# A change to a kernel

A Trainium2 kernel in raw Bass for eight cores. Each change is traced through the code before it is run; then its result is given, and at the end why.

## The inputs

From the reference program:

~~~python
kernel_name = 'mk_seq_postln_d1_jaxref_2048_fbcebd'
def setup_inputs(seed: int = 0):
    np.random.seed(seed)
    _w = jnp.asarray
    def _L0_attn_setup():
        import jax, jax.numpy as jnp
        import numpy as np
        D_MODEL = 2048
        N_HEADS = 16
        HEAD_DIM = D_MODEL // N_HEADS
        NEG_BIG = -1e+30
        key = jax.random.key(seed)
        ks = jax.random.split(key, 9)
        B, T = (2, 2048)
        s_in = 1.0 / np.sqrt(D_MODEL)
        s_hd = 1.0 / np.sqrt(D_MODEL)
        return {'q_input': jax.random.normal(ks[0], (B, T, D_MODEL), dtype=jnp.float32), 'Wq': jax.random.normal(ks[1], (D_MODEL, D_MODEL), dtype=jnp.float32) * s_in, 'bq': jnp.zeros((D_MODEL,), dtype=jnp.float32), 'Wk': jax.random.normal(ks[2], (HEAD_DIM, D_MODEL), dtype=jnp.float32) * s_in, 'bk': jnp.zeros((HEAD_DIM,), dtype=jnp.float32), 'Wv': jax.random.normal(ks[3], (HEAD_DIM, D_MODEL), dtype=jnp.float32) * s_in, 'bv': jnp.zeros((HEAD_DIM,), dtype=jnp.float32), 'Wo': jax.random.normal(ks[4], (D_MODEL, D_MODEL), dtype=jnp.float32) * s_hd, 'bo': jnp.zeros((D_MODEL,), dtype=jnp.float32)}
    _L0_attn_in = _L0_attn_setup()
    def _L0_ffn_setup():
        import jax, jax.numpy as jnp
        import numpy as np
        B, S, D, H = (4, 2048, 2048, 8192)
        def fwht(x):
            orig_shape = x.shape
            n = orig_shape[-1]
            x = x.reshape(-1, n)
            h = 1
            while h < n:
                xb = x.reshape(-1, n // (2 * h), 2, h)
                a = xb[:, :, 0, :]
                b = xb[:, :, 1, :]
                x = jnp.stack([a + b, a - b], axis=2).reshape(-1, n)
                h *= 2
            scale = jnp.asarray(1.0 / np.sqrt(n), dtype=x.dtype)
            return (x * scale).reshape(orig_shape)
        key = jax.random.key(seed)
        kx, k1, k2, k3 = jax.random.split(key, 4)
        x = jax.random.normal(kx, (B, S, D), dtype=jnp.float32)
        W1 = jax.random.normal(k1, (H, D), dtype=jnp.float32) * (1.0 / np.sqrt(D))
        W2 = jax.random.normal(k2, (D, H), dtype=jnp.float32) * (1.0 / np.sqrt(H))
        W3 = jax.random.normal(k3, (H, D), dtype=jnp.float32) * (1.0 / np.sqrt(D))
        return {'x': x, 'W1': W1, 'W2': W2, 'W3': W3}
    _L0_ffn_in = _L0_ffn_setup()
    _d = {
        "L0_attn_q_input": _L0_attn_in["q_input"],
        "L0_attn_Wq": _L0_attn_in["Wq"],
        "L0_attn_bq": _L0_attn_in["bq"],
        "L0_attn_Wk": _L0_attn_in["Wk"],
        "L0_attn_bk": _L0_attn_in["bk"],
        "L0_attn_Wv": _L0_attn_in["Wv"],
        "L0_attn_bv": _L0_attn_in["bv"],
        "L0_attn_Wo": _L0_attn_in["Wo"],
        "L0_attn_bo": _L0_attn_in["bo"],
        "L0_ffn_W1": _L0_ffn_in["W1"],
        "L0_ffn_W2": _L0_ffn_in["W2"],
        "L0_ffn_W3": _L0_ffn_in["W3"],
    }
    _x0 = _d["L0_attn_q_input"]
    _d["L0_attn_q_input"] = jax.random.normal(jax.random.fold_in(jax.random.key(seed), 1), (2, 4096, 2048), dtype=_x0.dtype)
    del _x0
    return _d
~~~

## The kernel

This version passes the check below. Parts that the changes do not touch are left out, as marked.

~~~python
import contextlib
import numpy as np
import ml_dtypes
import concourse.bass as bass
import concourse.mybir as mybir
from concourse.alu_op_type import AluOpType as ALU
from concourse.bass_utils import run_bass_kernel_spmd
F32 = mybir.dt.float32
BF16 = mybir.dt.bfloat16
U8 = mybir.dt.uint8
AF = mybir.ActivationFunctionType
AX = mybir.AxisListType
B, T, D, HN, HD, HF = 2, 4096, 2048, 16, 128, 8192
DC = D // 128
J = 8
NG = 4
SC = float(1.0 / np.sqrt(128.0))
FW = float(1.0 / np.sqrt(8192.0))
NEG = -1.0e30
EPS_LN = 1.0e-5
def build_program():
    nc = bass.Bass("TRN2", target_bir_lowering=False)
    XBT = nc.dram_tensor("XBT", [D, T], BF16, kind="ExternalInput")
    XW = nc.dram_tensor("XW", [128, DC * 1536], BF16, kind="ExternalInput")
    XOWN = nc.dram_tensor("XOWN", [1024, D], F32, kind="ExternalInput")
    WQH = nc.dram_tensor("WQH", [12, 128, DC * 128], BF16, kind="ExternalInput")
    WKS = nc.dram_tensor("WKS", [128, DC * 128], BF16, kind="ExternalInput")
    WVS = nc.dram_tensor("WVS", [128, DC * 128], BF16, kind="ExternalInput")
    WOS = nc.dram_tensor("WOS", [4, 128, 16 * 512], BF16, kind="ExternalInput")
    W1S = nc.dram_tensor("W1S", [64, 128, DC * 128], BF16, kind="ExternalInput")
    W3S = nc.dram_tensor("W3S", [64, 128, DC * 128], BF16, kind="ExternalInput")
    W2S = nc.dram_tensor("W2S", [4, 32, 128, 1024], BF16, kind="ExternalInput")
    BQC = nc.dram_tensor("BQC", [128, 16], F32, kind="ExternalInput")
    BKC = nc.dram_tensor("BKC", [128, 1], F32, kind="ExternalInput")
    BVR = nc.dram_tensor("BVR", [128, 128], F32, kind="ExternalInput")
    BOR = nc.dram_tensor("BOR", [128, D], F32, kind="ExternalInput")
    CONSTI = nc.dram_tensor("CONSTI", [128, 384], BF16, kind="ExternalInput")
    MASKI = nc.dram_tensor("MASKI", [128, 128], F32, kind="ExternalInput")
    EPSI = nc.dram_tensor("EPSI", [128, 2], F32, kind="ExternalInput")
    OUT = nc.dram_tensor("OUT", [J, 128, D], F32, kind="ExternalOutput")
    HIDD = nc.dram_tensor("HIDD", [2, 128, 64, 512], BF16)
    stack = contextlib.ExitStack()
    with stack:
        ent = stack.enter_context
        def sem(name):
            return ent(nc.semaphore(name))
        GA = ent(nc.sbuf_tensor("GA", [128, 209920], U8))
        CB = ent(nc.sbuf_tensor("CB", [128, 384], BF16))
        BQ = ent(nc.sbuf_tensor("BQ", [128, 16], F32))
        BK = ent(nc.sbuf_tensor("BK", [128, 1], F32))
        BVB = ent(nc.sbuf_tensor("BVB", [128, 128], F32))
        RS = ent(nc.sbuf_tensor("RS", [128, 16], F32))
        LNS = ent(nc.sbuf_tensor("LNS", [128, 256], F32))
        EPSB = ent(nc.sbuf_tensor("EPSB", [128, 2], F32))
        PS = ent(nc.psum_tensor("PS", [128, 4096], F32))
        pb = [PS[:, i * 512:i * 512 + 512] for i in range(8)]
        dCB = sem("dCB")
        dMask = sem("dMask")
# ... lines 59 to 68 left out
        dR = [sem("dR%d" % i) for i in range(8)]
# ... lines 70 to 80 left out
        tQK = sem("tQK")
        tAV = sem("tAV")
# ... lines 83 to 87 left out
        tH = sem("tH")
        tS2 = sem("tS2")
        tW2 = sem("tW2")
        tDend = sem("tDend")
        vQ = sem("vQ")
        vV = sem("vV")
        vMask = sem("vMask")
        vInit = sem("vInit")
        vSum = sem("vSum")
        vRec = sem("vRec")
        vAN = sem("vAN")
        vAT = sem("vAT")
        vO = sem("vO")
        vBN = sem("vBN")
# ... lines 102 to 113 left out
        sE = sem("sE")
# ... lines 115 to 117 left out
        sSil = sem("sSil")
        sHid = sem("sHid")
        sH2 = sem("sH2")
        sLn2 = sem("sLn2")
        sRs2 = sem("sRs2")
        sNM2 = sem("sNM2")
        pBO = sem("pBO")
        pNM = sem("pNM")
        block = ent(nc.Block())
        GB = GA.bitcast(BF16)
        GF = GA.bitcast(F32)
        def vb(off, n):
            return GB[:, off // 2: off // 2 + n]
        def vf(off, n):
            return GF[:, off // 4: off // 4 + n]
        O_R = 0
        O_WO = 65536
        O_B = 131072
        O_C = 163840
        O_KT = 163840
        O_VP = 172032
        O_MASK = 180736
        O_PB = 181248
        O_PD = 187392
        O_AN = 191488
        O_BO = 197632
        O_XTM = 205824
        O_E = 196608
        O_XTB = 0
        O_WK = 49152
        O_WQ = 57344
        O_XW = 81920
        R = vf(O_R, J * D)
        kT = vb(O_KT, 4096)
        VW = 136
        vP = vb(O_VP, 32 * VW)
        vP3 = vP.rearrange("p (s x) -> p s x", x=VW)
        maskP = vf(O_MASK, 128)
        pbuf = [vb(O_PB + i * 1024, 512) for i in range(6)]
        pdiag = [vb(O_PD + i * 1024, 512) for i in range(4)]
        attn = [vb(O_AN + i * 1024, 512) for i in range(2)]
        bo = vf(O_BO, 2048)
        x1tm = vb(O_XTM, 2048)
        qT4 = vb(O_B, DC * 1024).rearrange("p (k h x) -> p k h x", k=J, h=HN)
        attnT4 = qT4
        x1T4 = qT4
        woB = [vb(O_WO + i * 16384, 8192) for i in range(4)]
        hid = vb(O_WO, 64 * 512)
        wkB = vb(O_WK, 2048)
        wvB = vb(O_WK + 4096, 2048)
        xtb = [vb(O_XTB + i * 16384, 8192) for i in (1, 2, 0)]
        wqh = [vb(O_WQ + i * 4096, 2048) for i in range(6)]
        xw3 = vb(O_XW, DC * 1536).rearrange("p (c x) -> p c x", c=DC)
        w1b = [vb(O_C + i * 4096, 2048) for i in range(2)]
        w3b = [vb(O_C + 8192 + i * 4096, 2048) for i in range(2)]
        silu = [vf(O_C + 16384 + i * 2048, 512) for i in range(2)]
        hbuf = [vb(O_C + 20480 + i * 1024, 512) for i in range(2)]
# ... lines 175 to 179 left out
        NHIN = 20
        hin = [vb(o, 1024) for o in
               [O_E + i * 2048 for i in range(4)] + [O_B + 16384 + i * 2048 for i in range(8)]
               + [O_C + i * 2048 for i in range(8)]]
        IDN = CB[:, 0:128]
        H128 = CB[:, 128:256]
        H64x2 = CB[:, 256:384]
        NU = J * NG
        def n_exp(k, g):
            return NG * 4 * (k * (k + 1) // 2) + g * 4 * (k + 1)
        def n_full(k, g):
            return n_exp(k, g) - 4 * (k * NG + g)
        tiles = [(k, g, it) for k in range(J) for g in range(NG) for it in range(4 * (k + 1))]
        NT = len(tiles)
        def score_bank(n):
            return (0, 1, 7)[n % 3]
        def p_tile(k, g, it):
            if it < 4 * k:
                return pbuf[(n_full(k, g) + it) % 6]
            return pdiag[it - 4 * k]
        def cols(k, it):
            return slice(max(0, it - 4 * k) * 32, 128)
        def av_bank(u):
            return 2 + 2 * (u % 2)
        units = ([(0, 0), (1, 0), (0, 1), (1, 1)] + [(t, th) for t in range(2, 62) for th in range(2)]
                 + [(62, 0), (63, 0), (62, 1), (63, 1)])
        def g_bank(n):
            return (2, 4, 0, 6)[n % 4]
        def kv_at(blk, v, i):
            t = 1 + 7 * (blk - 6) + 3 * v
            return t + (3 * i // 64 if v else 3 * i // 16)
        def o_from(k):
            return 23 + 79 * k
        def o_at(k, i):
            if k == J - 2 and i >= 48:
                return NT
            return o_from(k) + (72 if k == J - 2 else 54) * i // 64 + i // 16
        def rstd_at(k):
            return o_from(k) + 61
        def norm_at(k):
            return o_from(k) + 64
        def xt_at(k, c4):
            return o_from(k) + 67 + 2 * c4
        def turn_at(u):
            return 3 if u < 2 * NG else 5
        def q_bank(h):
            return 2 * h if h < 4 else 2 * (h % 2)
        def k_bank(blk):
            return 6 if blk >= 6 else 4 + 2 * (blk % 2)
        def v_bank(blk):
            return 6 if blk >= 6 else 5 + 2 * (blk % 2)
        def row_stats(k):
            return LNS[:, k * 32:k * 32 + 32]
        def s2_bank(i):
            return (1, 0, 7, 6)[i % 4]
        def heads(t):
            return t.rearrange("p (h x) -> p h x", h=4)
        def tensor(e):
            def mm(out, lhsT, rhs, start, stop, tp=None):
                if tp is None:
                    return e.matmul(out, lhsT, rhs, start=start, stop=stop,
                                    skip_group_check=True)
                return e.matmul(out, lhsT, rhs, start=start, stop=stop,
                                skip_group_check=True, tile_position=tp)
            def q_mm(h, c, w):
                for th in range(2):
                    m = mm(pb[q_bank(h) + th][:], w, xw3[:, c, th * 512:th * 512 + 512],
                           c == 0, c == DC - 1)
                if c == DC - 1:
                    m.then_inc(tQ, 1)
            def q_head(h):
                e.wait_ge(dWQH[(h - 4) % 6], 16 * ((h - 4) // 6 + 1))
                e.wait_ge(sQ, h - 3 if h < 6 else h - 1)
                e.wait_ge(vQ, h - 3 if h < 6 else h - 1)
                for c in range(DC):
                    q_mm(h, c, wqh[(h - 4) % 6][:, c * 128:c * 128 + 128])
            def k_mm(blk, c):
                m = mm(pb[k_bank(blk)][:], wkB[:, c * 128:c * 128 + 128],
                       xtb[blk % 3][:, c * 512:c * 512 + 512], c == 0, c == DC - 1)
                if c == DC - 1:
                    m.then_inc(tK, 1)
            def v_mm(blk, i):
                kt, c = i // 16, i % 16
                m = mm(pb[v_bank(blk)][:, kt * 128:kt * 128 + 128],
                       xtb[blk % 3][:, c * 512 + kt * 128:c * 512 + kt * 128 + 128],
                       wvB[:, c * 128:c * 128 + 128], c == 0, c == DC - 1)
                if i == 63:
                    m.then_inc(tV, 1)
# ... lines 268 to 295 left out
            def turn(u):
                e.wait_ge(vAN, u + 1)
                for j in range(4):
                    m = mm(pb[av_bank(u)][:, j * 128:j * 128 + 128],
                           attn[u % 2][:, j * 128:j * 128 + 128], IDN, True, True)
                m.then_inc(tAT, 1)
            def av(k, g, it):
                u = k * NG + g
                nn = n_exp(k, g) + it
                if it == 0 and u >= 2:
                    e.wait_ge(vAT, u - 1)
                if it == 0 and g == 0:
                    e.wait_ge(vV, k + 1)
                e.wait_ge(sE, nn + 1)
                for j in range(4):
                    o = av_bank(u) * 512 + j * 256
                    m = mm(PS[:, o:o + 129], p_tile(k, g, it)[:, j * 128:j * 128 + 128],
                           vP3[:, it, 0:129], it == 0 and j % 2 == 0, it == 4 * k + 3)
                m.then_inc(tAV, 1)
            def o_mm(k, i, bank):
                oc, h = i // 16, i % 16
                if i == 0:
                    e.wait_ge(vAT, NG * (k + 1))
                if h == 0 and k == 0:
                    e.wait_ge(dWO[oc], 16)
                m = mm(pb[bank][:], attnT4[:, k, h, :],
                       woB[oc][:, h * 512:h * 512 + 512], h == 0, h == HN - 1)
                if h == HN - 1:
                    m.then_inc(tO, 1)
            def x1_turn(k, c4, bank):
                if c4 == 0:
                    e.wait_ge(vNM, k + 1)
                for ci in range(4):
                    c = c4 * 4 + ci
                    m = mm(pb[bank][:, ci * 128:ci * 128 + 128], x1tm[:, c * 128:c * 128 + 128], IDN,
                           True, True)
                m.then_inc(tXT, 1)
            def beside(nn):
                for blk in (6, 7):
                    for c in range(16):
                        if kv_at(blk, 0, c) == nn:
                            if c == 0:
                                e.wait_ge(dXTB[blk % 3], 48)
                                if blk == 6:
                                    e.wait_ge(sK, 6)
                                else:
                                    e.wait_ge(vV, 7)
                            k_mm(blk, c)
                    for i in range(64):
                        if kv_at(blk, 1, i) == nn:
                            if i == 0:
                                e.wait_ge(sK, blk + 1)
                            v_mm(blk, i)
                for k in range(J - 1):
                    for i in range(64):
                        if o_at(k, i) == nn:
                            if i == 0 and k == 0:
                                e.wait_ge(vV, 8)
                            elif i == 0:
                                e.wait_ge(vXT, 4 * k)
                            elif i % 16 == 0:
                                e.wait_ge(vO, 4 * k + i // 16)
                            o_mm(k, i, 6)
                    for c4 in range(4):
                        if k < J - 2 and xt_at(k, c4) == nn:
                            if c4 == 0:
                                e.wait_ge(vO, 4 * k + 4)
                            else:
                                e.wait_ge(vXT, 4 * k + c4)
                            x1_turn(k, c4, 6)
            e.wait_ge(dCB, 16)
            e.wait_ge(vInit, 2)
            e.wait_ge(sQ, 16)
            e.wait_ge(vQ, 16)
            for k in range(J):
                for g in range(NG):
                    u = k * NG + g
                    for it in range(4 * (k + 1)):
                        nn = n_exp(k, g) + it
                        if g == 0 and it == 0:
                            e.wait_ge(sK, k + 1)
                        if nn == 2:
                            e.wait_ge(vV, 6)
                        if nn >= 3:
                            e.wait_ge(sE, nn - 2)
                        cs = cols(k, it)
                        mm(heads(pb[score_bank(nn)])[:, :, cs], kT[:, it * 128:it * 128 + 128],
                           qT4[:, k, 4 * g:4 * g + 4, cs], True, True).then_inc(tQK, 1)
                        if nn >= 2:
                            av(*tiles[nn - 2])
                        if it == turn_at(u) and u > 0:
                            turn(u - 1)
                        beside(nn)
            av(*tiles[NT - 2])
            av(*tiles[NT - 1])
            beside(NT)
            turn(NU - 1)
            for i in range(64):
# ... lines 394 to 399 left out
                o_mm(7, i, bank)
            def chain(n, w, bank):
                th = units[n][1]
                for c in range(DC):
                    m = mm(pb[bank][:], w[:, c * 128:c * 128 + 128],
                           x1T4[:, 4 * th:4 * th + 4, c, :], c == 0, c == DC - 1)
                return m
            def h128(n):
                e.wait_ge(vHM, n + 1)
                mm(pb[g_bank(n)][:], H128, hbuf[n % 2], True, True).then_inc(tH, 1)
            for n in range(128):
                tau, th = units[n]
# ... lines 412 to 417 left out
                else:
                    e.wait_ge(sHid, n - 3)
                e.wait_ge(dW1[tau % 2], 16 * (tau // 2 + 1))
                chain(n, w1b[tau % 2], g_bank(n)).then_inc(tG, 1)
                if n == 1:
                    e.wait_ge(vO, 32)
# ... lines 424 to 429 left out
                if n >= 4:
                    e.wait_ge(vHM, n - 3)
                e.wait_ge(dW3[tau % 2], 16 * (tau // 2 + 1))
                chain(n, w3b[tau % 2], g_bank(n) + 1).then_inc(tL, 1)
            def stage2(tg, m):
                i = 64 * tg + m
# ... lines 436 to 448 left out
                mm(pb[s2_bank(i)][:], H64x2, hin[i // 2 % NHIN][:, i % 2 * 512:i % 2 * 512 + 512],
                   True, True).then_inc(tS2, 1)
            def down(ps_, m, tt):
                tg, pair = ps_ // 4, 32 * ps_ + m // 2
                if ps_ % 4 == 0 and tt == 0:
                    i = 64 * tg + m
                    if i % 2 == 0:
                        e.wait_ge(sH2, i // 2 + 1)
                    else:
                        e.wait_ge(vH2, i // 2 + 1)
                e.wait_ge(dW2[pair % NW2], 16 * (pair // NW2 + 1))
                if m == 0 and ps_ > 0:
                    e.wait_ge(vD, 4 * (ps_ - 1) + tt + 1)
                o = (m % 2) * 512
                d = mm(pb[2 + tt][:], hid[:, m * 512 + tt * 128:m * 512 + tt * 128 + 128],
                       w2b[pair % NW2][:, o:o + 512], m == 0, m == 63)
                if tt == 3 and m % 2 == 1:
                    d.then_inc(tW2, 1)
                elif m == 63:
                    d.then_inc(tDend, 1)
# ... lines 469 to 498 left out
                    stage2(ps_ // 4, 63)
                for tt in range(4):
                    for m in range(64 - last, 64):
                        down(ps_, m, tt)
        def vector(e):
            e.memset(vP3[:, :, 128:129], 1.0).then_inc(vInit, 1)
            e.memset(vb(O_PD, 4 * 512), 0.0).then_inc(vInit, 1)
            def q_out(h):
                e.wait_ge(tQ, h + 1)
                e.tensor_scalar_add(qT4[:, 4:8, h, :], heads(pb[q_bank(h) + 1]),
                                    BQ[:, h:h + 1]).then_inc(vQ, 1)
            def v_out(blk):
                e.wait_ge(tV, blk + 1)
                e.tensor_add(vP3[:, 4 * blk:4 * blk + 4, 0:128], heads(pb[v_bank(blk)]),
                             BVB[:].unsqueeze(1).to_broadcast([128, 4, 128])).then_inc(vV, 1)
            e.wait_ge(dBQ, 16)
# ... lines 515 to 525 left out
            def divide(u):
                ps = PS[:, av_bank(u) * 512:av_bank(u) * 512 + 1024].rearrange("p (h x) -> p h x", h=4)
                rs = RS[:, (u % 2) * 8:(u % 2) * 8 + 4]
                rec = RS[:, (u % 2) * 8 + 4:(u % 2) * 8 + 8]
                e.wait_ge(tAV, n_exp(*divmod(u + 1, NG)))
                e.tensor_scalar_add(rs, ps[:, :, 128], 1e-30).then_inc(vSum, 1)
                e.wait_ge(vSum, u + 1)
                e.reciprocal(rec, rs).then_inc(vRec, 1)
                e.wait_ge(vRec, u + 1)
                if u >= 2:
                    e.wait_ge(tAT, u - 1)
                e.tensor_mul(heads(attn[u % 2]), ps[:, :, 0:128],
                             rec.unsqueeze(2).to_broadcast([128, 4, 128])).then_inc(vAN, 1)
            def turned(u):
                k, g = u // NG, u % NG
                e.wait_ge(tAT, u + 1)
                e.tensor_copy(attnT4[:, k, 4 * g:4 * g + 4, :],
                              heads(pb[av_bank(u)])).then_inc(vAT, 1)
            def o_out(k, oc, bank):
                r = R[:, k * 2048 + oc * 512:k * 2048 + oc * 512 + 512]
                st = row_stats(k)
                if oc == 0:
                    e.wait_ge(pBO, k + 1)
                e.wait_ge(tO, 4 * k + oc + 1)
                e.tensor_add(r, pb[bank][:], r).then_inc(vO, 1)
                e.wait_ge(vO, 4 * k + oc + 1)
                e.bn_stats(st[:, oc * 6:oc * 6 + 6], r).then_inc(vBN, 1)
                if oc == 3:
                    e.wait_ge(vBN, 4 * k + 4)
                    e.bn_aggr(st[:, 24:26], st[:, 0:24]).then_inc(vAggr, 1)
            def norm(k):
                st = row_stats(k)
                e.wait_ge(sRs, k + 1)
                e.wait_ge(tXT, 4 * k)
                e.tensor_scalar(x1tm, R[:, k * 2048:k * 2048 + 2048], st[:, 24:25], st[:, 27:28],
                                op0=ALU.subtract, op1=ALU.mult).then_inc(vNM, 1)
            def x1_turned(k, c4, bank):
                e.wait_ge(tXT, 4 * k + c4 + 1)
                e.tensor_copy(x1T4[:, k, c4 * 4:c4 * 4 + 4, :], heads(pb[bank])).then_inc(vXT, 1)
            def beside(nn):
                for blk in (6, 7):
                    if kv_at(blk, 1, 63) == nn:
                        v_out(blk)
                for k in range(J - 1):
                    for oc in range(4):
                        if o_at(k, 16 * oc + 15) == nn:
                            o_out(k, oc, 6)
                    if k < J - 2 and norm_at(k) == nn:
                        norm(k)
                    for c4 in range(4):
                        if k < J - 2 and xt_at(k, c4) == nn:
                            x1_turned(k, c4, 6)
            e.wait_ge(dMask, 16)
            mask3 = maskP.rearrange("p (h x) -> p h x", h=4)
            for k in range(J):
                for g in range(NG):
                    u = k * NG + g
                    for it in range(4 * (k + 1)):
                        nn = n_exp(k, g) + it
                        if it >= 4 * k:
                            q4 = it - 4 * k
                            e.wait_ge(tQK, nn + 1)
                            b = heads(pb[score_bank(nn)])[:, :, q4 * 32:q4 * 32 + 32]
                            e.tensor_add(b, b, mask3).then_inc(vMask, 1)
                        if it == 1 and u > 0:
                            divide(u - 1)
                        if it == turn_at(u) and u > 0:
                            turned(u - 1)
                        beside(nn)
            divide(NU - 1)
            turned(NU - 1)
            o_out(6, 3, 6)
            norm(6)
            for oc in range(3):
                o_out(7, oc, (0, 1, 7, 6)[oc])
# ... lines 601 to 604 left out
            for n in range(128):
# ... lines 606 to 611 left out
                e.wait_ge(tL, n + 1)
                e.tensor_mul(hbuf[n % 2], silu[n % 2], pb[g_bank(n) + 1][:]).then_inc(vHM, 1)
            def s2_out(i):
                m = i % 64
                e.wait_ge(tS2, i + 1)
                e.tensor_copy(hid[:, m * 512:m * 512 + 512], pb[s2_bank(i)][:]).then_inc(vH2, 1)
            def quarter(ps_, tt):
                k, dq = 4 * (ps_ // 4) + tt, ps_ % 4
                if tt < 3:
                    e.wait_ge(tDend, 3 * ps_ + tt + 1)
                else:
                    e.wait_ge(tW2, 32 * (ps_ + 1))
                r = R[:, k * 2048 + dq * 512:k * 2048 + dq * 512 + 512]
                e.wait_ge(pNM, k + 1)
                e.tensor_add(r, pb[2 + tt][:], r).then_inc(vD, 1)
                e.wait_ge(vD, 4 * ps_ + tt + 1)
                e.bn_stats(row_stats(k)[:, dq * 6:dq * 6 + 6], r).then_inc(vBN2, 1)
            def normalise(k):
                st = row_stats(k)
                x = R[:, k * 2048 + 1024:k * 2048 + 2048]
                e.wait_ge(vBN2, 16 * (k // 4) + 12 + k % 4 + 1)
                e.bn_aggr(st[:, 24:26], st[:, 0:24]).then_inc(vAggr2, 1)
                e.wait_ge(sRs2, k + 1)
                e.wait_ge(vAggr2, k + 1)
                e.tensor_scalar(st[:, 28:29], st[:, 24:25], st[:, 27:28], -1.0,
                                op0=ALU.mult, op1=ALU.mult).then_inc(vNB2, 1)
                e.tensor_scalar(x, x, st[:, 24:25], st[:, 27:28],
                                op0=ALU.subtract, op1=ALU.mult).then_inc(vNM2, 1)
            for i in range(1, 64, 2):
                s2_out(i)
# ... lines 642 to 654 left out
                    quarter(ps_, tt)
                    if ps_ == 7:
                        normalise(4 + tt)
        def scalar(e):
            def q_out(h):
                e.wait_ge(tQ, h + 1)
                e.activation(qT4[:, 0:4, h, :], heads(pb[q_bank(h)]), AF.Identity,
                             bias=BQ[:, h:h + 1]).then_inc(sQ, 1)
            def k_out(blk):
                e.wait_ge(tK, blk + 1)
                e.activation(kT[:, blk * 512:blk * 512 + 512], pb[k_bank(blk)][:], AF.Identity,
                             bias=BK[:]).then_inc(sK, 1)
            e.wait_ge(dBQ, 16)
# ... lines 668 to 672 left out
                q_out(7 + blk)
            q_out(11)
            k_out(4)
            for h in (12, 13, 14, 15):
                q_out(h)
            k_out(5)
            full = [n_exp(k, g) + it for k in range(J) for g in range(NG) for it in range(4 * k)]
            def full_at(f):
                return full[f]
            def rstd(k):
                st = row_stats(k)
                e.wait_ge(vAggr, k + 1)
                e.activation(st[:, 26:27], st[:, 25:26], AF.Ln, bias=EPSB[:, 1:2]).then_inc(sLn, 1)
                e.wait_ge(sLn, k + 1)
                e.activation(st[:, 27:28], st[:, 26:27], AF.Exp, scale=-0.5).then_inc(sRs, 1)
            def x1_turned(k, c4, bank):
                e.wait_ge(tXT, 4 * k + c4 + 1)
                e.copy(x1T4[:, k, c4 * 4:c4 * 4 + 4, :], heads(pb[bank])).then_inc(sXT, 1)
            nmask = 0
            e.wait_ge(vInit, 2)
            e.wait_ge(dEPS, 16)
            for k in range(J):
                for g in range(NG):
                    u = k * NG + g
                    for it in range(4 * (k + 1)):
                        nn = n_exp(k, g) + it
                        if it >= 4 * k:
                            nmask += 1
                            e.wait_ge(vMask, nmask)
                            if u >= 1:
                                e.wait_ge(tAV, n_exp(k, g) - 4 + it - 4 * k + 1)
                        else:
                            e.wait_ge(tQK, nn + 1)
                            f = n_full(k, g) + it
                            if f >= 6:
                                e.wait_ge(tAV, full_at(f - 6) + 1)
                        cs = cols(k, it)
                        e.activation(heads(p_tile(k, g, it))[:, :, cs],
                                     heads(pb[score_bank(nn)])[:, :, cs], AF.Exp,
                                     scale=SC).then_inc(sE, 1)
                        for blk in (6, 7):
                            if kv_at(blk, 0, 15) == nn:
                                k_out(blk)
                        for kn in range(J - 2):
                            if rstd_at(kn) == nn:
                                rstd(kn)
            rstd(6)
# ... lines 720 to 722 left out
            def hid_out(n):
                e.wait_ge(tH, n + 1)
                if n >= 4:
                    e.wait_ge(dHst[n % 4], 16 * (n // 4))
                e.activation(hst[n % 4], pb[g_bank(n)][:], AF.Identity, scale=FW).then_inc(sHid, 1)
            for n in range(128):
                e.wait_ge(tG, n + 1)
                if n >= 2:
                    e.wait_ge(vHM, n - 1)
                e.activation(silu[n % 2], pb[g_bank(n)][:], AF.Silu).then_inc(sSil, 1)
                if n == 1:
                    for c4 in (0, 2):
# ... lines 735 to 737 left out
            def s2_out(i):
                m = i % 64
                e.wait_ge(tS2, i + 1)
                e.copy(hid[:, m * 512:m * 512 + 512], pb[s2_bank(i)][:]).then_inc(sH2, 1)
            def normalise(k):
                st = row_stats(k)
                x = R[:, k * 2048:k * 2048 + 1024]
                e.wait_ge(vAggr2, k + 1)
                e.activation(st[:, 26:27], st[:, 25:26], AF.Ln, bias=EPSB[:, 1:2]).then_inc(sLn2, 1)
                e.wait_ge(sLn2, k + 1)
                e.activation(st[:, 27:28], st[:, 26:27], AF.Exp, scale=-0.5).then_inc(sRs2, 1)
                e.wait_ge(sRs2, k + 1)
                e.wait_ge(vNB2, k + 1)
                e.activation(x, x, AF.Identity, bias=st[:, 28:29],
                             scale=st[:, 27:28]).then_inc(sNM2, 1)
# ... lines 753 to 760 left out
        def gpsimd(e):
            e.dma_start(BQ[:], BQC[:]).then_inc(dBQ, 16)
            e.dma_start(BK[:], BKC[:]).then_inc(dBK, 16)
            e.dma_start(BVB[:], BVR[:]).then_inc(dBV, 16)
            e.dma_start(maskP, MASKI[:]).then_inc(dMask, 16)
            e.dma_start(EPSB[:], EPSI[:]).then_inc(dEPS, 16)
            e.dma_start(CB[:], CONSTI[:]).then_inc(dCB, 16)
            e.wait_ge(dXW[12], 16)
            for h in range(4, 16):
                if h >= 7:
                    e.wait_ge(tQ, h - 3)
                e.dma_start(wqh[(h - 4) % 6], WQH[h - 4]).then_inc(dWQH[(h - 4) % 6], 16)
            e.dma_start(bo, BOR[:]).then_inc(dBO, 16)
            e.wait_ge(dBO, 16)
            for k in range(J):
                r = R[:, k * 2048:k * 2048 + 2048]
                e.wait_ge(dR[k], 16)
                e.tensor_add(r, r, bo).then_inc(pBO, 1)
            def norm(k):
                st = row_stats(k)
                r = R[:, k * 2048:k * 2048 + 2048]
                e.wait_ge(vNM, k + 1)
                e.tensor_scalar(r, r, st[:, 24:25], st[:, 27:28],
                                op0=ALU.subtract, op1=ALU.mult).then_inc(pNM, 1)
            for k in range(6):
                norm(k)
            e.wait_ge(tAV, NT)
            for tau in range(2):
                e.dma_start(w1b[tau], W1S[tau]).then_inc(dW1[tau], 16)
                e.dma_start(w3b[tau], W3S[tau]).then_inc(dW3[tau], 16)
            norm(6)
            norm(7)
            for tau in range(2, 64):
                n = units.index((tau - 2, 1))
                e.wait_ge(tG, n + 1)
                e.dma_start(w1b[tau % 2], W1S[tau]).then_inc(dW1[tau % 2], 16)
                e.wait_ge(tL, n + 1)
                e.dma_start(w3b[tau % 2], W3S[tau]).then_inc(dW3[tau % 2], 16)
            e.wait_ge(pBO, 8)
            for i in range(64):
                tg, mp = i // 32, i % 32
                if i == 0:
                    for sl in range(4):
                        e.wait_ge(dHst[sl], 16 * (32 if sl < 2 else 31))
                if i == 4:
                    e.wait_ge(tL, 128)
# ... lines 807 to 823 left out
        def sync(e):
# ... lines 825 to 834 left out
            def r_load(k):
                e.dma_start(R[:, k * 2048:k * 2048 + 2048],
                            XOWN[k * 128:k * 128 + 128, :]).then_inc(dR[k], 16)
            e.wait_ge(tQ, 16)
            e.dma_start(woB[0], WOS[0]).then_inc(dWO[0], 16)
# ... lines 840 to 848 left out
            def w2_load(pair):
                dq, mp = (pair // 32) % 4, pair % 32
                e.dma_start(w2b[pair % NW2], W2S[dq, mp]).then_inc(dW2[pair % NW2], 16)
            for n in range(128):
                tau, th = units[n]
                e.wait_ge(sHid, n + 1)
                e.dma_start(HIDD[th, :, tau], hst[n % 4]).then_inc(dHst[n % 4], 16)
                if n == 96:
                    for pair in range(5):
# ... lines 858 to 877 left out
def _host_inputs(inputs):
# ... lines 879 to 887 left out
    bo = np.asarray(inputs["L0_attn_bo"], f32)
# ... lines 889 to 891 left out
    C = np.ascontiguousarray
    bfc = ml_dtypes.bfloat16
    WQS = C(Wq[:512].reshape(512, 16, 128).transpose(2, 1, 0)).astype(bfc)
    WQH = C(Wq[512:].reshape(12, 128, 16, 128).transpose(0, 3, 2, 1)).reshape(12, 128, 2048).astype(bfc)
    WOS = C(Wo.reshape(4, 512, 16, 128).transpose(0, 3, 2, 1)).reshape(4, 128, 16 * 512).astype(bfc)
    WKS = C(Wk.reshape(128, 16, 128).transpose(2, 1, 0)).reshape(128, 16 * 128).astype(bfc)
    WVS = C(Wv.reshape(128, 16, 128).transpose(2, 1, 0)).reshape(128, 16 * 128).astype(bfc)
# ... lines 899 to 906 left out
    CONST = np.zeros((128, 384), dtype=bf)
    CONST[:, 0:128] = np.eye(128, dtype=bf)
    def hadamard(n):
        M = np.array([[1.0]], dtype=np.float32)
        while M.shape[0] < n:
            M = np.block([[M, M], [M, -M]])
        return M
# ... lines 914 to 920 left out
    for core in range(8):
        b, r = core // 4, core % 4
        xb = x[b]
        xbT = C(xb.T).astype(bfc)
        xown = C(xb.reshape(8, 4, 4, 32, D)[:, :, r].reshape(1024, D))
        xTown = C(xown.reshape(1024, 16, 128).transpose(2, 1, 0)).astype(bfc)
        XWa = C(np.concatenate([xTown, WQS], axis=2)).reshape(128, 16 * 1536)
        sp = np.arange(128)[:, None]
        tp = np.arange(32)[None, :]
        maskP = np.tile(np.where(sp >= r * 32 + tp, NEG, 0.0).astype(f32), (1, 4))
        in_maps.append({
            "XBT": xbT, "XW": XWa, "XOWN": xown,
            "WQH": WQH, "WKS": WKS, "WVS": WVS, "WOS": WOS,
            "W1S": W1S, "W3S": W3S, "W2S": W2S,
            "BQC": BQCa, "BKC": BKCa, "BVR": BVRa, "BOR": BORa,
            "CONSTI": CONST, "MASKI": maskP,
            "EPSI": EPSIv,
        })
    return in_maps
def kernel(**inputs):
    in_maps = _host_inputs(inputs)
    nc = build_program()
    res = run_bass_kernel_spmd(nc, in_maps, core_ids=list(range(8)))
    out = np.empty((B, T, D), dtype=np.float32)
    for core in range(8):
        b, r = core // 4, core % 4
        o = np.asarray(res.results[core]["OUT"])
        out[b].reshape(8, 4, 4, 32, D)[:, :, r] = o.reshape(8, 4, 32, D)
    return out
~~~

## The check

Each version is built for the chip and then run in the instruction-level simulator with its race detector on. The run must end, and the outputs must be finite and agree with the reference within bounds. A version can fail by a data race, a semaphore race, a deadlock, NaN or inf, wrong values, a read of memory that it has not written, or a refusal by the build. The simulator fills memory that was never written with NaN and refuses most reads of bytes that still belong to an earlier tile.

## Change 1, to the kernel above

~~~diff
--- before.py
+++ after.py
@@ -16,7 +16,7 @@
 NG = 4
 SC = float(1.0 / np.sqrt(128.0))
 FW = float(1.0 / np.sqrt(8192.0))
-NEG = -1.0e30
+BIG = 3.3895314e38
 EPS_LN = 1.0e-5
 def build_program():
     nc = bass.Bass("TRN2", target_bir_lowering=False)
@@ -35,7 +35,7 @@
     BVR = nc.dram_tensor("BVR", [128, 128], F32, kind="ExternalInput")
     BOR = nc.dram_tensor("BOR", [128, D], F32, kind="ExternalInput")
     CONSTI = nc.dram_tensor("CONSTI", [128, 384], BF16, kind="ExternalInput")
-    MASKI = nc.dram_tensor("MASKI", [128, 128], F32, kind="ExternalInput")
+    MASKI = nc.dram_tensor("MASKI", [128, 128], BF16, kind="ExternalInput")
     EPSI = nc.dram_tensor("EPSI", [128, 2], F32, kind="ExternalInput")
     OUT = nc.dram_tensor("OUT", [J, 128, D], F32, kind="ExternalOutput")
     HIDD = nc.dram_tensor("HIDD", [2, 128, 64, 512], BF16)
@@ -91,7 +91,6 @@
         tDend = sem("tDend")
         vQ = sem("vQ")
         vV = sem("vV")
-        vMask = sem("vMask")
         vInit = sem("vInit")
         vSum = sem("vSum")
         vRec = sem("vRec")
@@ -121,6 +120,7 @@
         sLn2 = sem("sLn2")
         sRs2 = sem("sRs2")
         sNM2 = sem("sNM2")
+        pMask = sem("pMask")
         pBO = sem("pBO")
         pNM = sem("pNM")
         block = ent(nc.Block())
@@ -138,7 +138,6 @@
         O_VP = 172032
         O_MASK = 180736
         O_PB = 181248
-        O_PD = 187392
         O_AN = 191488
         O_BO = 197632
         O_XTM = 205824
@@ -152,15 +151,15 @@
         VW = 136
         vP = vb(O_VP, 32 * VW)
         vP3 = vP.rearrange("p (s x) -> p s x", x=VW)
-        maskP = vf(O_MASK, 128)
-        pbuf = [vb(O_PB + i * 1024, 512) for i in range(6)]
-        pdiag = [vb(O_PD + i * 1024, 512) for i in range(4)]
+        maskP = vb(O_MASK, 128)
+        NP = 10
+        pbuf = [vb(O_PB + i * 1024, 512) for i in range(NP)]
         attn = [vb(O_AN + i * 1024, 512) for i in range(2)]
         bo = vf(O_BO, 2048)
         x1tm = vb(O_XTM, 2048)
-        qT4 = vb(O_B, DC * 1024).rearrange("p (k h x) -> p k h x", k=J, h=HN)
-        attnT4 = qT4
-        x1T4 = qT4
+        q6 = vb(O_B, DC * 1024).rearrange("p (k g j h x) -> p k g j h x", k=J, g=NG, j=4, h=4)
+        q4r = vb(O_B, DC * 1024).rearrange("p (k g x) -> p k g x", k=J, g=NG)
+        x1T4 = vb(O_B, DC * 1024).rearrange("p (k c x) -> p k c x", k=J, c=DC)
         woB = [vb(O_WO + i * 16384, 8192) for i in range(4)]
         hid = vb(O_WO, 64 * 512)
         wkB = vb(O_WK, 2048)
@@ -187,18 +186,16 @@
         NU = J * NG
         def n_exp(k, g):
             return NG * 4 * (k * (k + 1) // 2) + g * 4 * (k + 1)
-        def n_full(k, g):
-            return n_exp(k, g) - 4 * (k * NG + g)
         tiles = [(k, g, it) for k in range(J) for g in range(NG) for it in range(4 * (k + 1))]
         NT = len(tiles)
         def score_bank(n):
             return (0, 1, 7)[n % 3]
-        def p_tile(k, g, it):
-            if it < 4 * k:
-                return pbuf[(n_full(k, g) + it) % 6]
-            return pdiag[it - 4 * k]
-        def cols(k, it):
-            return slice(max(0, it - 4 * k) * 32, 128)
+        def p_tile(n):
+            return pbuf[n % NP]
+        def quarter_of(k, it):
+            return max(0, it - 4 * k)
+        def n_diag(k, g, it):
+            return 4 * (k * NG + g) + it - 4 * k + 1
         def av_bank(u):
             return 2 + 2 * (u % 2)
         units = ([(0, 0), (1, 0), (0, 1), (1, 1)] + [(t, th) for t in range(2, 62) for th in range(2)]
@@ -222,6 +219,13 @@
             return o_from(k) + 67 + 2 * c4
         def turn_at(u):
             return 3 if u < 2 * NG else 5
+        def bo_at(nn):
+            k, g, it = tiles[nn]
+            if k == 1 and it in (1, 2):
+                return 2 * g + it - 1
+            if k in (3, 4) and it in (1, 3, 5, 7) and 4 * (k - 3) + g < 6:
+                return 8 + 4 * (4 * (k - 3) + g) + it // 2
+            return None
         def q_bank(h):
             return 2 * h if h < 4 else 2 * (h % 2)
         def k_bank(blk):
@@ -306,11 +310,15 @@
                     e.wait_ge(vAT, u - 1)
                 if it == 0 and g == 0:
                     e.wait_ge(vV, k + 1)
-                e.wait_ge(sE, nn + 1)
-                for j in range(4):
+                q0 = quarter_of(k, it)
+                if it < 4 * k:
+                    e.wait_ge(sE, nn + 1)
+                else:
+                    e.wait_ge(pMask, n_diag(k, g, it))
+                for j in range(q0, 4):
                     o = av_bank(u) * 512 + j * 256
-                    m = mm(PS[:, o:o + 129], p_tile(k, g, it)[:, j * 128:j * 128 + 128],
-                           vP3[:, it, 0:129], it == 0 and j % 2 == 0, it == 4 * k + 3)
+                    m = mm(PS[:, o:o + 129], p_tile(nn)[:, j * 128:j * 128 + 128],
+                           vP3[:, it, 0:129], it == 0 and j % 2 == 0, it == 4 * k + j)
                 m.then_inc(tAV, 1)
             def o_mm(k, i, bank):
                 oc, h = i // 16, i % 16
@@ -318,7 +326,7 @@
                     e.wait_ge(vAT, NG * (k + 1))
                 if h == 0 and k == 0:
                     e.wait_ge(dWO[oc], 16)
-                m = mm(pb[bank][:], attnT4[:, k, h, :],
+                m = mm(pb[bank][:], q6[:, k, h // 4, :, h % 4, :],
                        woB[oc][:, h * 512:h * 512 + 512], h == 0, h == HN - 1)
                 if h == HN - 1:
                     m.then_inc(tO, 1)
@@ -364,7 +372,7 @@
                                 e.wait_ge(vXT, 4 * k + c4)
                             x1_turn(k, c4, 6)
             e.wait_ge(dCB, 16)
-            e.wait_ge(vInit, 2)
+            e.wait_ge(vInit, 1)
             e.wait_ge(sQ, 16)
             e.wait_ge(vQ, 16)
             for k in range(J):
@@ -378,9 +386,9 @@
                             e.wait_ge(vV, 6)
                         if nn >= 3:
                             e.wait_ge(sE, nn - 2)
-                        cs = cols(k, it)
-                        mm(heads(pb[score_bank(nn)])[:, :, cs], kT[:, it * 128:it * 128 + 128],
-                           qT4[:, k, 4 * g:4 * g + 4, cs], True, True).then_inc(tQK, 1)
+                        c0 = 128 * quarter_of(k, it)
+                        mm(pb[score_bank(nn)][:, c0:512], kT[:, it * 128:it * 128 + 128],
+                           q4r[:, k, g, c0:512], True, True).then_inc(tQK, 1)
                         if nn >= 2:
                             av(*tiles[nn - 2])
                         if it == turn_at(u) and u > 0:
@@ -502,10 +510,10 @@
                         down(ps_, m, tt)
         def vector(e):
             e.memset(vP3[:, :, 128:129], 1.0).then_inc(vInit, 1)
-            e.memset(vb(O_PD, 4 * 512), 0.0).then_inc(vInit, 1)
             def q_out(h):
                 e.wait_ge(tQ, h + 1)
-                e.tensor_scalar_add(qT4[:, 4:8, h, :], heads(pb[q_bank(h) + 1]),
+                e.tensor_scalar_add(q6[:, 4:8, h // 4, :, h % 4, :],
+                                    pb[q_bank(h) + 1].rearrange("p (k j x) -> p k j x", k=4, j=4),
                                     BQ[:, h:h + 1]).then_inc(vQ, 1)
             def v_out(blk):
                 e.wait_ge(tV, blk + 1)
@@ -539,13 +547,11 @@
             def turned(u):
                 k, g = u // NG, u % NG
                 e.wait_ge(tAT, u + 1)
-                e.tensor_copy(attnT4[:, k, 4 * g:4 * g + 4, :],
-                              heads(pb[av_bank(u)])).then_inc(vAT, 1)
+                e.tensor_copy(q4r[:, k, g, :], pb[av_bank(u)][:]).then_inc(vAT, 1)
             def o_out(k, oc, bank):
                 r = R[:, k * 2048 + oc * 512:k * 2048 + oc * 512 + 512]
                 st = row_stats(k)
-                if oc == 0:
-                    e.wait_ge(pBO, k + 1)
+                e.wait_ge(pBO, 4 * k + oc + 1)
                 e.wait_ge(tO, 4 * k + oc + 1)
                 e.tensor_add(r, pb[bank][:], r).then_inc(vO, 1)
                 e.wait_ge(vO, 4 * k + oc + 1)
@@ -575,18 +581,11 @@
                     for c4 in range(4):
                         if k < J - 2 and xt_at(k, c4) == nn:
                             x1_turned(k, c4, 6)
-            e.wait_ge(dMask, 16)
-            mask3 = maskP.rearrange("p (h x) -> p h x", h=4)
             for k in range(J):
                 for g in range(NG):
                     u = k * NG + g
                     for it in range(4 * (k + 1)):
                         nn = n_exp(k, g) + it
-                        if it >= 4 * k:
-                            q4 = it - 4 * k
-                            e.wait_ge(tQK, nn + 1)
-                            b = heads(pb[score_bank(nn)])[:, :, q4 * 32:q4 * 32 + 32]
-                            e.tensor_add(b, b, mask3).then_inc(vMask, 1)
                         if it == 1 and u > 0:
                             divide(u - 1)
                         if it == turn_at(u) and u > 0:
@@ -658,7 +657,8 @@
         def scalar(e):
             def q_out(h):
                 e.wait_ge(tQ, h + 1)
-                e.activation(qT4[:, 0:4, h, :], heads(pb[q_bank(h)]), AF.Identity,
+                e.activation(q6[:, 0:4, h // 4, :, h % 4, :],
+                             pb[q_bank(h)].rearrange("p (k j x) -> p k j x", k=4, j=4), AF.Identity,
                              bias=BQ[:, h:h + 1]).then_inc(sQ, 1)
             def k_out(blk):
                 e.wait_ge(tK, blk + 1)
@@ -676,9 +676,6 @@
             for h in (12, 13, 14, 15):
                 q_out(h)
             k_out(5)
-            full = [n_exp(k, g) + it for k in range(J) for g in range(NG) for it in range(4 * k)]
-            def full_at(f):
-                return full[f]
             def rstd(k):
                 st = row_stats(k)
                 e.wait_ge(vAggr, k + 1)
@@ -688,27 +685,17 @@
             def x1_turned(k, c4, bank):
                 e.wait_ge(tXT, 4 * k + c4 + 1)
                 e.copy(x1T4[:, k, c4 * 4:c4 * 4 + 4, :], heads(pb[bank])).then_inc(sXT, 1)
-            nmask = 0
-            e.wait_ge(vInit, 2)
             e.wait_ge(dEPS, 16)
             for k in range(J):
                 for g in range(NG):
                     u = k * NG + g
                     for it in range(4 * (k + 1)):
                         nn = n_exp(k, g) + it
-                        if it >= 4 * k:
-                            nmask += 1
-                            e.wait_ge(vMask, nmask)
-                            if u >= 1:
-                                e.wait_ge(tAV, n_exp(k, g) - 4 + it - 4 * k + 1)
-                        else:
-                            e.wait_ge(tQK, nn + 1)
-                            f = n_full(k, g) + it
-                            if f >= 6:
-                                e.wait_ge(tAV, full_at(f - 6) + 1)
-                        cs = cols(k, it)
-                        e.activation(heads(p_tile(k, g, it))[:, :, cs],
-                                     heads(pb[score_bank(nn)])[:, :, cs], AF.Exp,
+                        c0 = 128 * quarter_of(k, it)
+                        e.wait_ge(tQK, nn + 1)
+                        if nn >= NP:
+                            e.wait_ge(tAV, nn - NP + 1)
+                        e.activation(p_tile(nn)[:, c0:512], pb[score_bank(nn)][:, c0:512], AF.Exp,
                                      scale=SC).then_inc(sE, 1)
                         for blk in (6, 7):
                             if kv_at(blk, 0, 15) == nn:
@@ -772,31 +759,39 @@
                 e.dma_start(wqh[(h - 4) % 6], WQH[h - 4]).then_inc(dWQH[(h - 4) % 6], 16)
             e.dma_start(bo, BOR[:]).then_inc(dBO, 16)
             e.wait_ge(dBO, 16)
-            for k in range(J):
-                r = R[:, k * 2048:k * 2048 + 2048]
-                e.wait_ge(dR[k], 16)
-                e.tensor_add(r, r, bo).then_inc(pBO, 1)
+            e.wait_ge(dMask, 16)
+            for nn in range(NT):
+                k, g, it = tiles[nn]
+                if it >= 4 * k:
+                    q0 = 128 * quarter_of(k, it)
+                    p = p_tile(nn)[:, q0:q0 + 128]
+                    e.wait_ge(sE, nn + 1)
+                    e.tensor_tensor(p, p, maskP, op=ALU.min).then_inc(pMask, 1)
+                if bo_at(nn) is not None:
+                    kr, oc = bo_at(nn) // 4, bo_at(nn) % 4
+                    r = R[:, kr * 2048 + oc * 512:kr * 2048 + oc * 512 + 512]
+                    if oc == 0:
+                        e.wait_ge(dR[kr], 16)
+                    e.tensor_add(r, r, bo[:, oc * 512:oc * 512 + 512]).then_inc(pBO, 1)
             def norm(k):
                 st = row_stats(k)
                 r = R[:, k * 2048:k * 2048 + 2048]
                 e.wait_ge(vNM, k + 1)
                 e.tensor_scalar(r, r, st[:, 24:25], st[:, 27:28],
                                 op0=ALU.subtract, op1=ALU.mult).then_inc(pNM, 1)
-            for k in range(6):
-                norm(k)
             e.wait_ge(tAV, NT)
             for tau in range(2):
                 e.dma_start(w1b[tau], W1S[tau]).then_inc(dW1[tau], 16)
                 e.dma_start(w3b[tau], W3S[tau]).then_inc(dW3[tau], 16)
-            norm(6)
-            norm(7)
             for tau in range(2, 64):
                 n = units.index((tau - 2, 1))
                 e.wait_ge(tG, n + 1)
                 e.dma_start(w1b[tau % 2], W1S[tau]).then_inc(dW1[tau % 2], 16)
                 e.wait_ge(tL, n + 1)
                 e.dma_start(w3b[tau % 2], W3S[tau]).then_inc(dW3[tau % 2], 16)
-            e.wait_ge(pBO, 8)
+                if tau < 10:
+                    norm(tau - 2)
+            e.wait_ge(pBO, 32)
             for i in range(64):
                 tg, mp = i // 32, i % 32
                 if i == 0:
@@ -927,7 +922,7 @@
         XWa = C(np.concatenate([xTown, WQS], axis=2)).reshape(128, 16 * 1536)
         sp = np.arange(128)[:, None]
         tp = np.arange(32)[None, :]
-        maskP = np.tile(np.where(sp >= r * 32 + tp, NEG, 0.0).astype(f32), (1, 4))
+        maskP = np.tile(np.where(sp >= r * 32 + tp, 0.0, BIG).astype(bfc), (1, 4))
         in_maps.append({
             "XBT": xbT, "XW": XWa, "XOWN": xown,
             "WQH": WQH, "WKS": WKS, "WVS": WVS, "WOS": WOS,
~~~

### Trace

**Step 1. Inventory, in diff order.**
- `NEG` becomes `BIG`; MASKI becomes bf16 and holds 0 or BIG.
- `vMask` goes, `pMask` comes: the semaphore count is unchanged.
- `pdiag` goes; `pbuf` has NP=10 slots; `maskP` is a bf16 view.
- `qT4`/`attnT4` become `q6` (k g j h x) and `q4r`; `x1T4` gets its own view.
- `p_tile(n)`, `quarter_of`, `n_diag` and `bo_at` are new; `n_full` and `cols` go.
- `av`: waits pMask on diagonal tiles, skips j<q0, stop per j.
- `o_mm`: stationary from `q6`. Score matmul: columns c0:512.
- Tensor waits vInit 1; the scalar wait on vInit goes; the memset of pdiag goes.
- Vector: q_out, turned, the pBO waits per oc; the mask add goes.
- Scalar: q_out, exp with one reuse wait.
- GpSimd: min per diagonal tile, bias adds in quarters, norms moved into the W1/W3 loop, pBO 32.
- Host: mask values.

**Step 2. Bytes.** pbuf runs 181248 + 10·1024 = 191488, which is exactly `O_AN`. maskP is 256 bytes at 180736, where vP ends (172032 + 8704). q6 has 8·4·4·4·32 = 16384 elements, the same as DC·1024. Nothing grows.

**Step 3. Does the token order survive?** Host rows are (k, j, 32), so a k-slice holds 128 tokens ordered (j,x). q_out splits the bank "(k j x)" and writes `q6[:, 0:4, h // 4, :, h % 4, :]`, three free dims on each side with matching counts 4,4,32. Group (k,g) then holds 512 columns ordered (j,h,x). The AV output for j has rows (h,x); `divide` treats the four 128-wide parts separately; `turn` transposes each back to (h,x) columns at j·128; `q4r[:, k, g, :]` takes them in that order. `o_mm` reads `q6[:, k, h // 4, :, h % 4, :]`, 4×32 = 128 columns in token order (j,x). This matches XOWN rows and the output reshape. Dim 0 stays the partition in every view. The stationary steps 128 between runs of 32, a plain free-dim pattern.

**Step 4. Is the causal mask placed right?** Query position is 512k + 128j + 32r + x; key tile it starts at 128·it. With q0 = it−4k, j<q0 is wholly in the future and is skipped, j>q0 is wholly visible, and j=q0 needs `sp >= r*32+tp` blocked. The min covers columns 128·q0..+128, ordered (h,x), and the mask is 32 columns tiled four times. Mask 0 gives min(exp,0)=0; BIG leaves the value. Could exp overflow before being masked? Scores have about unit scale after SC, so it stays small. BIG rounds to the finite bf16 maximum. Position 0 has sum 0 and gets 1e-30 added, giving 0 as before.

**Step 5. PSUM flags.** `it == 0 and j % 2 == 0` still starts each bank, and q0=0 at it=0 for every k, so j=0 and j=2 always run. j=1 and j=3 follow with clear bits and overwrite, the idiom the Trainium skill's PSUM page allows for disjoint columns of one bank. For k=0: it=1 writes j=1..3, it=3 only j=3. Stops fall at it=4k+j, each j's last matmul. tAV sits on j=3, and matmuls complete in program order per the TensorE page.

**Step 6. Unwritten reads?** Score, exp and AV all begin at 128·q0 in the same tile, so columns under q0 are neither written nor read. The zero fill of pdiag is no longer needed. vInit is now incremented once and the tensor queue waits for 1.

**Step 7. Tile reuse.** nn=10 uses slot 0 and waits tAV 1, the AV of tile 0. That tile is diagonal, so its AV waited pMask 1, which covers the min. Middle, nn=300: wait tAV 291, tile 290. Last, nn=575: wait tAV 566. PE runs QK(nn) then av(nn−2), so ten slots cannot starve. Score bank nn%3 waits sE nn−2, the exp of nn−3, now the bank's only reader. Bank 7 at nn=2 still waits vV 6.

**Step 8. pMask counts.** Tile (0,0,0): n_diag=1. Tile (1,0,4): 4·4+0+1=17, after 16 diagonal tiles. Last: 4·31+3+1=128. GpSimd increments in tile order; its min waits sE nn+1 and dMask. Operands are SBUF only and each core works on its own partitions.

**Step 9. bo_at.** k=1 gives 2g+it−1 = 0..7. k=3 gives 8..23; k=4 with g=0,1 gives 24..31. Total 32 in rising order, which agrees with `wait_ge(pBO, 32)`. Vector's first use: o_out(0,0) at nn=23+12=35 wants pBO 1, produced at nn=17. R[2] is added from nn=97, used from 193. R[7] is added from nn=181 and used at the end. Each comes earlier than its need.

**Step 10. Can a dR wait close a cycle?** GpSimd now holds masks behind `wait_ge(dR[kr], 16)`. R[0..1] lie over xtb[2] (block 5), R[2..3] over block 6's buffer, R[4..5] over block 7's, R[6] over wk/wv; the last V matmul is at nn=13, before nn=17. The wqh bytes under R[7] are free once tQ reaches 16. The sync lines with the r_load waits are partly left out, so their exact conditions are not shown; the bytes impose no later one.

**Step 11. Moved norms.** tau=2..9 runs norm(0..7). tau=2 waits tG 3 and tL 3, then vNM 1. norm(7) wants vNM 8, which the th=1 half of x1T4 needs anyway. `quarter` waits pNM k+1 before touching R or the statistics, and normalise follows quarter. The W loads for tau 10 onward do not depend on stage 2, so no cycle forms.

**Step 12. Late overlaps.** silu and hbuf lie over maskP and pbuf; their first write follows tG, which needs the W1 load issued after `wait_ge(tAV, NT)`, which follows every min. hin over `bo` waits pBO 32. Turned(u) overwrites q(k,g) after tAT, which comes after all the unit's score matmuls. x1T4 covers the same bytes as before.

**Step 13. Weighing.** No fault was found. The riskiest new access is GpSimd's in-place min between exp and AV, closed by `e.wait_ge(pMask, n_diag(k, g, it))` and, for reuse, `e.wait_ge(tAV, nn - NP + 1)`. The remaining doubt lies in left-out sync waits and in acceptance of the 4×32 stationary. The forecast is a pass.

Verdict before the run: it passes the check (chance of passing: 87 in 100).

### Result

The version was refused by the build.

~~~text
AssertionError: matmul: the stationary operand (lhsT) lowers to [[104960, 128], [128, 4], [1, 32]], which must be a [K, M] pattern with exactly one free dimension (got 3 dims including the partition dim); slice or rearrange lhsT so its free dims merge (the compiler back end: "RHS AP can only have one free dimension")
  line 396, in tensor: beside(nn)
  line 366, in beside: o_mm(k, i, 6)
  line 329, in o_mm: m = mm(pb[bank][:], q6[:, k, h // 4, :, h % 4, :],
  line 244, in mm: return e.matmul(out, lhsT, rhs, start=start, stop=stop,
~~~

## Trying a fix

The build refuses the stationary operand of `o_mm(k, i, 6)`: `[[104960, 128], [128, 4], [1, 32]]`. The 104960 is GA's row in bf16 elements, 209920 / 2, over 128 partitions. `q6[:, k, h // 4, :, h % 4, :]` leaves j and x free; one head's four runs of 32 lie 4·32 = 128 elements apart, so they cannot merge. The changed `o_mm` line sets this off; step 3 called that pattern plain. Each head needs its 128 columns, ordered (j, x), in one free dimension, while the scores here are laid out as (j, h, x). `turned` replaces a unit's queries anyway, so it can write its 512 columns as (h, j, x) in the same bytes, keeping the query layout and the mask scheme. The other printed stationaries each have one free run.

~~~diff
--- before.py
+++ after.py
@@ -161,4 +161,5 @@
         q4r = vb(O_B, DC * 1024).rearrange("p (k g x) -> p k g x", k=J, g=NG)
         x1T4 = vb(O_B, DC * 1024).rearrange("p (k c x) -> p k c x", k=J, c=DC)
+        attnT4 = vb(O_B, DC * 1024).rearrange("p (k h x) -> p k h x", k=J, h=HN)
         woB = [vb(O_WO + i * 16384, 8192) for i in range(4)]
         hid = vb(O_WO, 64 * 512)
@@ -327,5 +328,5 @@
                 if h == 0 and k == 0:
                     e.wait_ge(dWO[oc], 16)
-                m = mm(pb[bank][:], q6[:, k, h // 4, :, h % 4, :],
+                m = mm(pb[bank][:], attnT4[:, k, h, :],
                        woB[oc][:, h * 512:h * 512 + 512], h == 0, h == HN - 1)
                 if h == HN - 1:
@@ -548,5 +549,6 @@
                 k, g = u // NG, u % NG
                 e.wait_ge(tAT, u + 1)
-                e.tensor_copy(q4r[:, k, g, :], pb[av_bank(u)][:]).then_inc(vAT, 1)
+                e.tensor_copy(attnT4[:, k, 4 * g:4 * g + 4, :].rearrange("p h (j x) -> p h j x", j=4),
+                              pb[av_bank(u)].rearrange("p (j h x) -> p h j x", j=4, h=4)).then_inc(vAT, 1)
             def o_out(k, oc, bank):
                 r = R[:, k * 2048 + oc * 512:k * 2048 + oc * 512 + 512]
~~~

`attnT4[:, k, h, :]` is one run of 128, which the matmul accepts. The copy covers the same 512 columns of unit (k, g), still after tAT and counted once by vAT, so no wait or space changes. The new risk is the copy's permuted PSUM source with three free dimensions; `q_out` uses as many. The build stopped in the tensor queue, so a fault in the vector, scalar or GpSimd lines could still be hidden. A pass is likelier. Chance of passing: 82 in 100.

The patched version was refused by the build.

~~~text
AssertionError: tensor_tensor on nc.gpsimd: min with in0 dt.bfloat16, in1 dt.bfloat16 and out dt.bfloat16 has no Pool-engine datapath: with a floating-point out the Pool engine runs only pow, or add, subtract and mult on floating-point inputs (neuron-cc: NCC_IBIR766 "the Pool engine only supports pow/add/subtract/mult for float TensorTensor", or NCC_IXCG966 / NCC_IXCG083 when in0 is a 32- or 64-bit integer); use nc.vector.tensor_tensor
  line 939, in kernel: nc = build_program()
  line 872, in build_program: block.gpsimd(gpsimd)
  line 771, in gpsimd: e.tensor_tensor(p, p, maskP, op=ALU.min).then_inc(pMask, 1)
~~~

### A second try, on top of the first

The first fault is gone: the build passed the tensor queue and now refuses a GpSimd line, which the first fault hid. `e.tensor_tensor(p, p, maskP, op=ALU.min)` has in0, in1 and out in bf16, and the message says that with a floating-point out the Pool engine runs only pow, or add, subtract and mult on floating-point inputs. The change moved the mask there and picked min against 0 or BIG. A repair needs an allowed operation that clears blocked weights and keeps the others: mult by 0 or 1, both exact in bf16. So the host's BIG must become 1 along with the operation; BIG times a weight would ruin the values. Going to `nc.vector` would move the mask off GpSimd, undoing that part of the change. The other printed GpSimd compute lines use add, subtract and mult.

~~~diff
--- before.py
+++ after.py
@@ -17,5 +17,5 @@
 SC = float(1.0 / np.sqrt(128.0))
 FW = float(1.0 / np.sqrt(8192.0))
-BIG = 3.3895314e38
+KEEP = 1.0
 EPS_LN = 1.0e-5
 def build_program():
@@ -769,5 +769,5 @@
                     p = p_tile(nn)[:, q0:q0 + 128]
                     e.wait_ge(sE, nn + 1)
-                    e.tensor_tensor(p, p, maskP, op=ALU.min).then_inc(pMask, 1)
+                    e.tensor_tensor(p, p, maskP, op=ALU.mult).then_inc(pMask, 1)
                 if bo_at(nn) is not None:
                     kr, oc = bo_at(nn) // 4, bo_at(nn) % 4
@@ -925,5 +925,5 @@
         sp = np.arange(128)[:, None]
         tp = np.arange(32)[None, :]
-        maskP = np.tile(np.where(sp >= r * 32 + tp, 0.0, BIG).astype(bfc), (1, 4))
+        maskP = np.tile(np.where(sp >= r * 32 + tp, 0.0, KEEP).astype(bfc), (1, 4))
         in_maps.append({
             "XBT": xbT, "XW": XWa, "XOWN": xown,
~~~

Mult on bf16 inputs is among the operations the message allows. A finite weight times 1 is unchanged and times 0 is 0, so the first token's sum is still 0 plus 1e-30. An infinite exponential would give NaN where min gave 0, but scores of about unit scale stay far from that. Waits, counts and bytes do not move. What remains open is the run: races, and left-out lines around the dR waits and the moved norms. Chance of passing: 83 in 100.

The patched version passed the check.

The run confirms that the patched version builds and passes the check; it was not run on a chip. Both refusals are cured: the stationary is one run, and the mask uses an operation that the Pool engine has. No printed wait or count changed. Given up are the plain 512-column copy in `turned`, now permuted, and the min against BIG. The patched version's passing run has the one-run stationary and the multiplication together.

## Why change 1 failed

Two rules decide the case, one on an operand's pattern and one on an engine's operations, both stated by the build. A plain matmul's stationary operand (not DoubleRow) must come down to exactly one free dimension once its free dims merge, and a Pool `tensor_tensor` with a floating-point out runs only pow, add, subtract and mult, so it has no min. Before the change neither was at stake: `attnT4[:, k, h, :]` was one contiguous run, and the mask was an add on the vector queue, `e.tensor_add(b, b, mask3)`.

On a chip. The build refuses this version, so no program exists and nothing reaches a chip.

The trace in hindsight. Step 3 went wrong. It wrote "The stationary steps 128 between runs of 32, a plain free-dim pattern": the right numbers, but whether a matmul takes such a pattern as lhsT was never checked. Step 13 did name "acceptance of the 4×32 stationary" as remaining doubt, yet still forecast a pass.

The printed code showed the contrast: stationaries such as `x1tm[:, c * 128:c * 128 + 128]` have one free dim, and a multi-dim view such as `x1T4[:, 4 * th:4 * th + 4, c, :]` appears as the moving operand.

Steps 4 and 8 missed the second fault. Step 4 worked out what min gives, and step 8 checked the counts, the memory and the partitions, but neither asked whether the Pool engine has that operation. The other printed GpSimd arithmetic is add, subtract and mult.

The token order in step 3, the place of the mask in step 4 and the pMask counts in step 8 hold, and the patched version keeps them, except that `turned` now stores a unit's result as (h, j, x).

To carry over. When a layout change re-slices a tensor used as lhsT, write out its step/count pairs and see that the free dims merge into one; a view that is fine as the moving operand, or as an engine's output, may be refused as the stationary. When work moves to another engine, check that this engine has the operation for those dtypes.
